# A change to a kernel

A Trainium2 kernel in raw Bass for eight cores. Each change is traced through the code before it is run; then its result is given, and at the end why.

## The inputs

From the reference program:

~~~python
kernel_name = 'mk_seq_preln_d1_jaxref_2048_0dc755'
~~~

The reference program's inputs, by name, type and shape, before any split over the cores:

~~~text
L0_attn_x: float32 [2, 4096, 2048]
L0_attn_wq: float32 [2048, 2048]
L0_attn_wk: float32 [2048, 512]
L0_attn_wv: float32 [2048, 512]
L0_attn_wo: float32 [2048, 2048]
L0_ffn_w_gate: float32 [8192, 2048]
L0_ffn_w_up: float32 [8192, 2048]
L0_ffn_w_down: float32 [2048, 8192]
~~~

## The kernel

This version passes the check below. Parts that the changes do not touch are left out, as marked.

~~~python
import numpy as np
from contextlib import ExitStack
import concourse.bass as bass
import concourse.mybir as mybir
from concourse.bass_utils import run_bass_kernel_spmd
from concourse.alu_op_type import AluOpType as OP
F32 = mybir.dt.float32
BF16 = mybir.dt.bfloat16
I32 = mybir.dt.int32
AF = mybir.ActivationFunctionType
AX = mybir.AxisListType.X
B, T, DM = 2, 4096, 2048
H, KVH, HD = 16, 4, 128
NREP = H // KVH
CH = 512
NCH = T // CH
KCH = DM // 128
SCALE = float(1.0 / np.sqrt(np.float32(HD)))
NEG = -1.0e30
EPS = 1e-5
FI = 8192
NTOK = 1024
NT = NTOK // 128
def build_nc():
    nc = bass.Bass("TRN2", target_bir_lowering=False)
    ctx = ExitStack()
    TE, VE, SE, SY, GP = nc.tensor, nc.vector, nc.scalar, nc.sync, nc.gpsimd
    def dram(name, shape, dt, kind):
        return nc.dram_tensor(name, shape, dt, kind=kind).ap()
    d_xq = dram("xq_rows", [NTOK, DM], F32, "ExternalInput")
    d_xkv = dram("x_kv", [T, DM], F32, "ExternalInput")
    d_xT = dram("x_cols", [40, 128, 2048], F32, "ExternalInput")
    d_wq = dram("wq", [16, 128, 2048], F32, "ExternalInput")
    d_wk = dram("wk", [4, 128, 2048], F32, "ExternalInput")
    d_wv = dram("wv", [4, 128, 2048], F32, "ExternalInput")
    d_wo = dram("wo", [16, 128, 2048], F32, "ExternalInput")
    d_wg = dram("wg", [64, 128, 2048], F32, "ExternalInput")
    d_wu = dram("wu", [64, 128, 2048], F32, "ExternalInput")
    d_wd = dram("wd_blocks", [64, 128, 2048], F32, "ExternalInput")
    d_mask = dram("mask", [128, CH], BF16, "ExternalInput")
    d_ident = dram("ident", [128, 128], BF16, "ExternalInput")
    d_identf = dram("identf", [128, 128], F32, "ExternalInput")
    d_out = dram("out", [NTOK, DM], F32, "ExternalOutput")
    d_h = dram("h_spill", [FI // 128, 128, NTOK], F32, "Internal")
    d_rsp = dram("res_spill", [NTOK, DM], F32, "Internal")
    d_q = [dram(f"q_spill{x}", [H, 128, NTOK], BF16, "Internal") for x in "hl"]
    d_k = [dram(f"k_spill{x}", [KVH, 128, T], BF16, "Internal") for x in "hl"]
    d_v = [dram(f"v_spill{x}", [KVH, 128, T // 128, HD], BF16, "Internal") for x in "hl"]
    d_o = [dram(f"o_spill{x}", [NT, KVH, 128, NREP * 128], BF16, "Internal") for x in "hl"]
    def sem(name):
        return ctx.enter_context(nc.semaphore(name))
    def sb(stack, name, shape, dt):
        return stack.enter_context(nc.sbuf_tensor(name, shape, dt))
    def ps(stack, name, shape, dt):
        return stack.enter_context(nc.psum_tensor(name, shape, dt))
    pbar = sem("pbar")
    bars = [0]
    def barrier():
        bars[0] += 5
        TE.drain().then_inc(pbar, 1)
        VE.drain().then_inc(pbar, 1)
        SE.drain().then_inc(pbar, 1)
        GP.drain().then_inc(pbar, 1)
        SY.drain().then_inc(pbar, 1)
        TE.wait_ge(pbar, bars[0])
        VE.wait_ge(pbar, bars[0])
        SE.wait_ge(pbar, bars[0])
        GP.wait_ge(pbar, bars[0])
        SY.wait_ge(pbar, bars[0])
    ident_s = sb(ctx, "ident_s", [128, 128], BF16)
    identf_s = sb(ctx, "identf_s", [128, 128], F32)
    eps_s = sb(ctx, "eps_s", [128, 1], F32)
    wacc = sb(ctx, "wacc", [128, 240], F32)
    wsml = sb(ctx, "wsml", [128, 16], F32)
    fin = sb(ctx, "fin", [128, 16], F32)
    s_cst, s_eps = sem("cst"), sem("eps")
    abs_src = [d[i] for d in (d_wg, d_wu, d_wd) for i in range(64)]
    ABS_N = 144
    ABS_V = 2 * (len(abs_src) - ABS_N)
    abs_in = [sem("abs_in0"), sem("abs_in1")]
    abs_done = sem("abs_done")
    def abs_load(a, buf):
        SE.dma_start(out=buf[:, (a % 2) * 2048:(a % 2 + 1) * 2048],
                     in_=abs_src[a]).then_inc(abs_in[a % 2], 16)
    def abs_sum(a, buf, end):
        sl = buf[:, (a % 2) * 2048:(a % 2 + 1) * 2048]
        SE.wait_ge(abs_in[a % 2], 16 * (a // 2 + 1))
        SE.activation(sl, sl, AF.Abs, accum_out=wacc[:, a:a + 1]).then_inc(abs_done, 1)
        if a + 2 < end:
            SE.wait_ge(abs_done, a + 1)
            abs_load(a + 2, buf)
    ABS_P = 80
    NCI = 10
    groups = [(ci, gi) for ci in range(NCI) for gi in range(16 if ci < 2 else 8)]
    NG = len(groups)
    first_group = [groups.index((ci, 0)) for ci in range(NCI)] + [NG]
    tiles_in = [[] for _ in range(NG)]
    loads_in = [[] for _ in range(NG)]
    blocks_in = [[] for _ in range(NG)]
    spread_after = {}
    for ci in range(1, NCI):
        f = first_group[ci - 1]
        at = 5 if ci == 1 else f
        spread_after[at] = ci
        for t in range(4):
            tiles_in[1 + t if ci == 1 else f - 4 + t].append(4 * ci + t)
            loads_in[at + (0, 0, 3, 4)[t]].append(4 * ci + t)
            blocks_in[at + (2, 3, 5, 6)[t]].append(4 * ci + t)
    def stage_p():
        st = ExitStack()
        x_sb = sb(st, "x_sb", [128, DM], F32)
        xt = sb(st, "xt", [128, 2 * 2048], F32)
        lnt = [[sb(st, f"lnt{x}0", [128, KCH * CH], BF16)] for x in "hl"]
        first_rows = ExitStack()
        x_first = sb(first_rows, "x_first", [128, 4 * DM], F32)
        first_rows.close()
        for x in range(2):
            lnt[x].append(sb(st, f"lnt{'hl'[x]}1", [128, KCH * CH], BF16))
        first_cols = ExitStack()
        xt_first = sb(first_cols, "xt_first", [128, 2 * 2048], F32)
        first_cols.close()
        wk = [sb(st, f"wk{x}", [128, KCH * 512], BF16) for x in "hl"]
        wv = [sb(st, f"wv{x}", [128, KCH * 512], BF16) for x in "hl"]
        wf = sb(st, "wf", [128, 3 * 2048], F32)
        wq = [sb(st, f"wq{x}", [128, 2 * 2048], BF16) for x in "hl"]
        og = [sb(st, f"og{x}", [128, 2 * 512], BF16) for x in "hl"]
        mean_b = sb(st, "mean_b", [128, 512], F32)
        bn6 = sb(st, "bn6", [128, 2 * 24], F32)
        bn2 = sb(st, "bn2", [128, 2 * 40], F32)
        std = sb(st, "std", [128, 40], F32)
        rst = sb(st, "rst", [128, 40], F32)
        pb = [ps(st, f"pb{i}", [128, 512], F32) for i in range(4)]
        mb = [ps(st, f"mb{i}", [128, 512], F32) for i in range(2)]
        rb = [ps(st, f"rb{i}", [128, 512], F32) for i in range(2)]
        x_in = [sem("x_in0"), sem("x_in1")]
        xf_in = [sem(f"xf_in{i}") for i in range(4)]
        x_free, ln_var, ln_std, ln_rst = sem("x_free"), sem("ln_var"), sem("ln_std"), sem("ln_rst")
        m_turned, m_copied = sem("m_turned"), sem("m_copied")
        t_in = [sem("t_in0"), sem("t_in1")]
        tf_in = [sem("tf_in0"), sem("tf_in1")]
        y_first = sem("y_first")
        y_sub, y_mul, y_hi, y_lo = sem("y_sub"), sem("y_mul"), sem("y_hi"), sem("y_lo")
        w_in = [sem(f"w_in{i}") for i in range(3)]
        w_hi, w_lo = sem("w_hi"), sem("w_lo")
        g_done, p_hi, p_lo = sem("g_done"), sem("p_hi"), sem("p_lo")
        o_st = [sem(f"o_st{i}") for i in range(2)]
        items = []
        item_of_q = {}
        for gq in range(32):
            item_of_q[gq] = len(items)
            items.append(("q", gq))
            if 13 <= gq < 21:
                items.append(("kv", gq - 13))
        kv_items_done = max(i for i, x in enumerate(items) if x[0] == "kv") + 1
        def items_for(gq):
            if gq >= 32:
                return []
            i = item_of_q[gq]
            return [i, i + 1] if 13 <= gq < 21 else [i]
        def item_dst(i, x):
            kind, n = items[i]
            if kind == "q":
                return wq[x][:, (n % 2) * 2048:(n % 2 + 1) * 2048]
            w = (wk, wv)[n // 4][x]
            return w[:, (n % 4) * 2048:(n % 4 + 1) * 2048]
        def item_src(i):
            return wf[:, (i % 3) * 2048:(i % 3 + 1) * 2048]
        def tile_rows(j):
            return d_xq[j * 128:(j + 1) * 128, :] if j < 8 else d_xkv[(j - 8) * 128:(j - 7) * 128, :]
        def sync():
            def load_x(j):
                if j < 4:
                    SY.dma_start(out=x_first[:, j * DM:(j + 1) * DM],
                                 in_=tile_rows(j)).then_inc(xf_in[j], 16)
                    return
                for e in (2 * j, 2 * j + 1):
                    if e >= 10:
                        SY.wait_ge(x_free, e - 9)
                    SY.dma_start(out=x_sb[:, (e % 2) * 1024:(e % 2 + 1) * 1024],
                                 in_=tile_rows(j)[:, (e % 2) * 1024:(e % 2 + 1) * 1024]
                                 ).then_inc(x_in[e % 2], 16)
            def load_t(n):
                if n in (2, 3):
                    SY.dma_start(out=block_src(n), in_=d_xT[n]).then_inc(tf_in[n - 2], 16)
                    return
                if n >= 4:
                    SY.wait_ge(y_lo, n - 1 if n >= 6 else n - 3)
                SY.dma_start(out=block_src(n), in_=d_xT[n]).then_inc(t_in[n % 2], 16)
            def load_w(i):
                kind, n = items[i]
                if i >= 3:
                    SY.wait_ge(w_lo, i - 2)
                src = d_wq[n % 16] if kind == "q" else (d_wk, d_wv)[n // 4][n % 4]
                SY.dma_start(out=item_src(i), in_=src).then_inc(w_in[i % 3], 16)
            def store(g):
                ci, gi = groups[g]
                SY.wait_ge(p_lo, g + 1)
                for x in range(2):
                    if ci < 2:
                        dst = d_q[x][gi, :, ci * 512:(ci + 1) * 512]
                    elif gi < 4:
                        dst = d_k[x][gi, :, (ci - 2) * 512:(ci - 1) * 512]
                    else:
                        dst = d_v[x][:, :, (ci - 2) * 4 + gi - 4, :].rearrange("g p c -> p g c")
                    src = og[x][:, (g % 2) * 512:(g % 2 + 1) * 512]
                    if ci >= 2 and gi >= 4:
                        src = src.rearrange("p (g c) -> p g c", g=KVH)
                    SY.dma_start(out=dst, in_=src).then_inc(o_st[g % 2], 16)
            load_x(0)
            load_x(1)
            SY.dma_start(out=identf_s[:, :], in_=d_identf).then_inc(s_cst, 16)
            SY.dma_start(out=ident_s[:, :], in_=d_ident).then_inc(s_cst, 16)
            load_x(2)
            load_x(3)
            load_t(0)
            load_w(0)
            for n in range(1, 4):
                load_t(n)
            load_w(1)
            load_w(2)
            load_x(4)
            for g in range(NG):
                if g >= 1:
                    store(g - 1)
                for i in items_for(g + 3):
                    load_w(i)
                for n in loads_in[g]:
                    load_t(n)
                if g + 1 < NG:
                    for j in tiles_in[g + 1]:
                        if j > 4:
                            load_x(j)
            store(NG - 1)
            for i in range(2):
                SY.wait_ge(o_st[i], 32 * (NG // 2))
        def tensor():
            def spread(j):
                ci, t = divmod(j, 4)
                TE.wait_ge(ln_rst, j + 1)
                if t == 0 and ci >= 2:
                    TE.wait_ge(m_copied, ci - 1)
                    TE.wait_ge(y_mul, 4 * (ci - 1))
                c = slice(t * 128, (t + 1) * 128)
                TE.transpose(mb[ci % 2][:, c], bn2[:, 2 * j:2 * j + 1].to_broadcast([128, 128]),
                             identf_s[:, :])
                TE.transpose(rb[ci % 2][:, c], rst[:, j:j + 1].to_broadcast([128, 128]),
                             identf_s[:, :]).then_inc(m_turned, 1)
            TE.wait_ge(s_cst, 32)
            for j in range(4):
                spread(j)
            for g, (ci, gi) in enumerate(groups):
                if ci < 2:
                    TE.wait_ge(w_lo, item_of_q[g] + 1)
                elif g == 32:
                    TE.wait_ge(w_lo, kv_items_done)
                if g >= 4:
                    TE.wait_ge(p_lo, g - 3)
                xh, xl = lnt[0][ci % 2], lnt[1][ci % 2]
                out = pb[g % 4][:, :]
                for k in range(KCH):
                    a, z = (k == 0), (k == KCH - 1)
                    ks = slice(k * 512, (k + 1) * 512)
                    if gi == 0 and k % 4 == 0:
                        TE.wait_ge(y_lo, 4 * ci + k // 4 + 1)
                    if gi < 4 or ci < 2:
                        if ci < 2:
                            c = (g % 2) * 2048 + k * 128
                            wh, wl = wq[0][:, c:c + 128], wq[1][:, c:c + 128]
                        else:
                            c = k * 512 + gi * 128
                            wh, wl = wk[0][:, c:c + 128], wk[1][:, c:c + 128]
                        TE.matmul(out, wh, xh[:, ks], start=a, stop=False)
                        TE.matmul(out, wh, xl[:, ks], start=False, stop=False)
                        t = TE.matmul(out, wl, xh[:, ks], start=False, stop=z)
                    else:
                        c = k * 512 + (gi - 4) * 128
                        TE.matmul(out, xh[:, c:c + 128], wv[0][:, ks], start=a, stop=False)
                        TE.matmul(out, xh[:, c:c + 128], wv[1][:, ks], start=False, stop=False)
                        t = TE.matmul(out, xl[:, c:c + 128], wv[0][:, ks], start=False, stop=z)
                t.then_inc(g_done, 1)
                if g in spread_after:
                    for t in range(4):
                        spread(4 * spread_after[g] + t)
        def block_dst(n, x):
            ci, q = divmod(n, 4)
            return lnt[x][ci % 2][:, q * 2048:(q + 1) * 2048]
        def block_src(n):
            if n in (2, 3):
                return xt_first[:, (n - 2) * 2048:(n - 1) * 2048]
            return xt[:, (n % 2) * 2048:(n % 2 + 1) * 2048]
        def by_token(ap):
            return ap.rearrange("p (k c) -> p k c", k=4)
        def scalar():
            def root(j):
                SE.wait_ge(ln_var, j + 1)
                SE.activation(std[:, j:j + 1], bn2[:, 2 * j + 1:2 * j + 2], AF.Sqrt,
                              bias=eps_s[:, 0:1], scale=1.0).then_inc(ln_std, 1)
            def mean_copy(ci):
                SE.wait_ge(m_turned, 4 * (ci + 1))
                if ci >= 1:
                    SE.wait_ge(y_sub, 4 * ci - 1)
                SE.copy(mean_b[:, :], mb[ci % 2][:, :]).then_inc(m_copied, 1)
            def block_hi(n):
                ci = n // 4
                SE.wait_ge(y_mul, n + 1)
                if n % 4 == 0 and ci >= 2:
                    SE.wait_ge(g_done, first_group[ci - 1])
                SE.copy(block_dst(n, 0), block_src(n)).then_inc(y_hi, 1)
            def weight_hi(i):
                kind, n = items[i]
                SE.wait_ge(w_in[i % 3], 16 * (i // 3 + 1))
                if kind == "q" and n >= 2:
                    SE.wait_ge(g_done, n - 1)
                SE.copy(item_dst(i, 0), item_src(i)).then_inc(w_hi, 1)
            SE.wait_ge(s_eps, 1)
            abs_first = first_group[2]
            abs_next = 0
            for j in range(4):
                root(j)
            mean_copy(0)
            weight_hi(0)
            block_hi(0)
            for n in range(1, 4):
                block_hi(n)
            for g in range(NG):
                for i in items_for(g + 1):
                    weight_hi(i)
                for j in tiles_in[g]:
                    root(j)
                if g >= 1 and g - 1 in spread_after:
                    mean_copy(spread_after[g - 1])
                if g == abs_first:
                    SE.wait_ge(w_lo, len(items))
                    abs_load(0, wf)
                    abs_load(1, wf)
                if g > abs_first and abs_next < ABS_P:
                    abs_sum(abs_next, wf, ABS_P)
                    abs_next += 1
                for n in blocks_in[g]:
                    block_hi(n)
                SE.wait_ge(g_done, g + 1)
                if g >= 2:
                    SE.wait_ge(o_st[g % 2], 32 * (g // 2))
                SE.copy(og[0][:, (g % 2) * 512:(g % 2 + 1) * 512],
                        pb[g % 4][:, :]).then_inc(p_hi, 1)
                if g > abs_first and (g % 4 == 0 or g >= NG - 4) and abs_next < ABS_P:
                    abs_sum(abs_next, wf, ABS_P)
                    abs_next += 1
            assert abs_next == ABS_P
        def vector():
            def stats(j):
                c = 24 * (j % 2)
                for e in (2 * j, 2 * j + 1):
                    if j < 4:
                        VE.wait_ge(xf_in[j], 16)
                        x = x_first[:, j * DM:(j + 1) * DM]
                    else:
                        VE.wait_ge(x_in[e % 2], 16 * (e // 2 - 3))
                        x = x_sb[:, :]
                    for k in (2 * (e % 2), 2 * (e % 2) + 1):
                        t = VE.bn_stats(bn6[:, c + 6 * k:c + 6 * (k + 1)],
                                        x[:, 512 * k:512 * (k + 1)])
                    if j >= 4:
                        t.then_inc(x_free, 1)
                VE.drain()
                VE.bn_aggr(bn2[:, 2 * j:2 * j + 2], bn6[:, c:c + 24]).then_inc(ln_var, 1)
                VE.wait_ge(ln_std, j + 1)
                VE.reciprocal(rst[:, j:j + 1], std[:, j:j + 1]).then_inc(ln_rst, 1)
            def first_sub():
                VE.wait_ge(t_in[0], 16)
                VE.wait_ge(m_copied, 1)
                x = by_token(block_src(0))
                VE.tensor_tensor(x, x, mean_b[:, :].unsqueeze(1).to_broadcast([128, 4, 512]),
                                 op=OP.subtract).then_inc(y_first, 1)
            def block_mul(n):
                ci = n // 4
                if n == 0:
                    VE.wait_ge(y_first, 1)
                else:
                    VE.wait_ge(y_sub, n)
                if n % 4 == 0:
                    VE.wait_ge(m_turned, 4 * (ci + 1))
                x = by_token(block_src(n))
                VE.tensor_tensor(x, x, rb[ci % 2][:, :].unsqueeze(1).to_broadcast([128, 4, 512]),
                                 op=OP.mult).then_inc(y_mul, 1)
            def block_lo(n):
                VE.wait_ge(y_hi, n + 1)
                VE.tensor_tensor(block_dst(n, 1), block_src(n), block_dst(n, 0),
                                 op=OP.subtract).then_inc(y_lo, 1)
            def weight_lo(i):
                VE.wait_ge(w_hi, i + 1)
                VE.tensor_tensor(item_dst(i, 1), item_src(i), item_dst(i, 0),
                                 op=OP.subtract).then_inc(w_lo, 1)
            VE.memset(eps_s[:, :], EPS).then_inc(s_eps, 1)
            for j in range(4):
                stats(j)
            first_sub()
            block_mul(0)
            weight_lo(0)
            block_lo(0)
            block_mul(1)
            block_mul(2)
            block_lo(1)
            block_mul(3)
            block_lo(2)
            block_lo(3)
            for g in range(NG):
                for i in items_for(g + 1):
                    weight_lo(i)
                for j in tiles_in[g]:
                    stats(j)
                for n in blocks_in[g]:
                    block_mul(n)
                    block_lo(n)
                VE.wait_ge(p_hi, g + 1)
                c = slice((g % 2) * 512, (g % 2 + 1) * 512)
                VE.tensor_tensor(og[1][:, c], pb[g % 4][:, :], og[0][:, c],
                                 op=OP.subtract).then_inc(p_lo, 1)
        def gpsimd():
            for n in range(1, 4 * NCI):
                ci = n // 4
                if n in (2, 3):
                    GP.wait_ge(tf_in[n - 2], 16)
                else:
                    GP.wait_ge(t_in[n % 2], 16 * (n // 2 if n >= 4 else 1))
                if n % 4 == 0 or n == 1:
                    GP.wait_ge(m_copied, ci + 1)
                x = by_token(block_src(n))
                GP.tensor_tensor(x, x, mean_b[:, :].unsqueeze(1).to_broadcast([128, 4, 512]),
                                 op=OP.subtract).then_inc(y_sub, 1)
        sync()
        tensor()
        vector()
        scalar()
        gpsimd()
        barrier()
        st.close()
    tile_order = (7, 0, 6, 1, 5, 2, 4, 3)
    units = [(g, i) for g in range(KVH) for i in tile_order]
    steps = [(u, g, i, c) for u, (g, i) in enumerate(units) for c in range(i + 1)]
    NS = len(steps)
    first_step, last_step = {}, {}
    for s, (u, g, i, c) in enumerate(steps):
        first_step.setdefault(u, s)
        last_step[u] = s
    GSTEPS = NS // KVH
    LE, LT = 8, 10
    RING = 11
    def stage_a():
        st = ExitStack()
        s_ring = sb(st, "s_ring", [128, RING * 2048], F32)
        kb = [[sb(st, f"kb{x}{i}", [128, T], BF16) for i in range(2)] for x in "hl"]
        vb = [[sb(st, f"vb{x}{i}", [128, T], BF16) for i in range(2)] for x in "hl"]
        mask_s = sb(st, "mask_s", [128, CH], BF16)
        qb = [sb(st, f"qb{x}", [128, 3 * 512], BF16) for x in "hl"]
        pt = [sb(st, f"pt{x}", [128, 4 * 512], BF16) for x in "hl"]
        of = sb(st, "of", [128, 512], F32)
        rb = sb(st, "rb", [128, 512], F32)
        ob = [sb(st, f"ob{x}", [128, 2 * 512], BF16) for x in "hl"]
        ab = sb(st, "ab2", [128, 2 * 2048], F32)
        av = sb(st, "av", [128, 3 * 1024], F32)
        cm = sb(st, "cm", [128, 16 * 4], F32)
        nb = sb(st, "nb", [128, 2 * 4], F32)
        dn = sb(st, "dn", [128, 2 * 32], F32)
        ds = sb(st, "ds", [128, 4], F32)
        rd = sb(st, "rd", [128, 2 * 4], F32)
        sp = [ps(st, f"sp{i}", [128, 512], F32) for i in range(3)]
        tp = [ps(st, f"tp{i}", [128, 512], F32) for i in range(2)]
        op = [ps(st, f"op{i}", [128, 512], F32) for i in range(2)]
        rp = ps(st, "rp", [128, 512], F32)
        av_in = [sem(f"av_in{i}") for i in range(3)]
        av_done = sem("av_done")
        kv_in = [sem("kv_in0"), sem("kv_in1")]
        q_in = [sem(f"q_in{i}") for i in range(3)]
        s_done, s_cp, s_nb, s_x = sem("s_done"), sem("s_cp"), sem("s_nb"), sem("s_x")
        a_t, a_hi, a_lo, a_v = sem("a_t"), sem("a_hi"), sem("a_lo"), sem("a_v")
        s_rd, s_r, s_rb, s_of = sem("s_rd"), sem("s_r"), sem("s_rb"), sem("s_of")
        s_oh, s_ol = sem("s_oh"), sem("s_ol")
        st_o = [sem("st_o0"), sem("st_o1")]
        END = NS + LT + 3
        def half_tile(h):
            return av[:, (h % 3) * 1024:(h % 3 + 1) * 1024]
        def ring(s, r):
            o = (s % RING) * 2048 + r * 512
            return s_ring[:, o:o + 512]
        def sync():
            def load_kv(g):
                if g >= 2:
                    SY.wait_ge(a_v, 4 * GSTEPS * (g - 1))
                for x in range(2):
                    SY.dma_start(out=kb[x][g % 2][:, :], in_=d_k[x][g]).then_inc(kv_in[g % 2], 16)
                for x in range(2):
                    SY.dma_start(out=vb[x][g % 2][:, :].rearrange("p (k c) -> p k c", c=128),
                                 in_=d_v[x][g]).then_inc(kv_in[g % 2], 16)
            def load_q(u):
                g, i = units[u]
                if u >= 3:
                    SY.wait_ge(s_done, 4 * (last_step[u - 3] + 1))
                for x in range(2):
                    SY.dma_start(out=qb[x][:, (u % 3) * 512:(u % 3 + 1) * 512].rearrange(
                                     "p (h c) -> p h c", h=4),
                                 in_=d_q[x][4 * g:4 * g + 4, :, i * 128:(i + 1) * 128].rearrange(
                                     "h p c -> p h c")).then_inc(q_in[u % 3], 16)
            def store_o(u):
                g, i = units[u]
                SY.wait_ge(s_ol, u + 1)
                for x in range(2):
                    SY.dma_start(out=d_o[x][i, g], in_=ob[x][:, (u % 2) * 512:(u % 2 + 1) * 512]
                                 ).then_inc(st_o[u % 2], 16)
            def load_half(h):
                if h >= 3:
                    SY.wait_ge(av_done, h - 2)
                SY.dma_start(out=half_tile(h),
                             in_=abs_src[ABS_N + h // 2][:, (h % 2) * 1024:(h % 2 + 1) * 1024]
                             ).then_inc(av_in[h % 3], 16)
            load_q(0)
            SY.dma_start(out=mask_s[:, :], in_=d_mask).then_inc(s_cst, 16)
            load_kv(0)
            load_q(1)
            load_kv(1)
            load_q(2)
            for h in range(3):
                load_half(h)
            next_half = 3
            for n in range(END + 1):
                if n >= 4 and n % 3 != 0 and next_half < ABS_V:
                    load_half(next_half)
                    next_half += 1
                for u in range(len(units)):
                    if u >= 3 and n == last_step[u - 3] + 1:
                        load_q(u)
                    if n == last_step[u] + LT + 3:
                        store_o(u)
                for g in range(2, KVH):
                    if n == GSTEPS * (g - 1) + LT + 2:
                        load_kv(g)
            assert next_half == ABS_V
            SY.wait_ge(st_o[0], 32 * 16)
            SY.wait_ge(st_o[1], 32 * 16)
        def tensor():
            def scores(s, r):
                u, g, i, c = steps[s]
                e = 4 * s + r
                if r == 0 and c == 0:
                    TE.wait_ge(q_in[u % 3], 32 * (u // 3 + 1))
                    if s % GSTEPS == 0:
                        TE.wait_ge(kv_in[g % 2], 64 * (g // 2 + 1))
                if e >= 3:
                    TE.wait_ge(s_cp, e - 2)
                qc = slice((u % 3) * 512 + r * 128, (u % 3) * 512 + (r + 1) * 128)
                kc = slice(c * 512, (c + 1) * 512)
                kh, kl = kb[0][g % 2][:, kc], kb[1][g % 2][:, kc]
                out = sp[e % 3][:, :]
                if c == i:
                    TE.matmul(out, ident_s[:, :], mask_s[:, :], start=True, stop=False)
                TE.matmul(out, qb[0][:, qc], kh, start=(c < i), stop=False)
                TE.matmul(out, qb[0][:, qc], kl, start=False, stop=False)
                TE.matmul(out, qb[1][:, qc], kh, start=False, stop=True).then_inc(s_done, 1)
            def turn(s, r):
                e = 4 * s + r
                if r == 0:
                    TE.wait_ge(s_x, 4 * (s + 1))
                if e >= 2:
                    TE.wait_ge(a_lo, e - 1)
                for h in range(4):
                    o = (s % RING) * 2048 + h * 512 + r * 128
                    t = TE.transpose(tp[e % 2][:, h * 128:(h + 1) * 128], s_ring[:, o:o + 128],
                                     identf_s[:, :])
                t.then_inc(a_t, 1)
            def values(e):
                s, r = divmod(e, 4)
                u, g, i, c = steps[s]
                TE.wait_ge(a_lo, e + 1)
                if c == 0 and r == 0 and u >= 2:
                    TE.wait_ge(s_of, u - 1)
                lo = 32 * r if c == i else 0
                vs = slice((c * 4 + r) * 128, (c * 4 + r + 1) * 128)
                vh, vl = vb[0][g % 2][:, vs], vb[1][g % 2][:, vs]
                pc = slice((e % 4) * 512, (e % 4 + 1) * 512)
                ph = pt[0][:, pc].rearrange("p (h c) -> p h c", h=4)[:, :, lo:]
                pl = pt[1][:, pc].rearrange("p (h c) -> p h c", h=4)[:, :, lo:]
                out = op[u % 2][:, :].rearrange("p (h c) -> p h c", h=4)[:, :, lo:]
                last = c == i and r == 3
                TE.matmul(out, vh, ph, start=(c == 0 and r == 0), stop=False)
                TE.matmul(out, vh, pl, start=False, stop=False)
                TE.matmul(out, vl, ph, start=False, stop=last).then_inc(a_v, 1)
                if last:
                    TE.wait_ge(s_rd, u + 1)
                    if u >= 1:
                        TE.wait_ge(s_rb, u)
                    for h in range(4):
                        k = (u % 2) * 4 + h
                        t = TE.transpose(rp[:, h * 128:(h + 1) * 128],
                                         rd[:, k:k + 1].to_broadcast([128, 128]), identf_s[:, :])
                    t.then_inc(s_r, 1)
            TE.wait_ge(s_cst, 48)
            for n in range(END):
                for r in range(4):
                    if n < NS:
                        scores(n, r)
                    if 0 <= n - LT < NS:
                        turn(n - LT, r)
                    e = 4 * (n - LT) + r - 2
                    if 0 <= e < 4 * NS:
                        values(e)
        def vector():
            def take(s, r):
                u, g, i, c = steps[s]
                e = 4 * s + r
                col = (s % 16) * 4 + r
                acc = cm[:, col:col + 1]
                VE.wait_ge(s_done, e + 1)
                if s >= RING and r == 0:
                    VE.wait_ge(a_t, 4 * (s - RING + 1))
                if c > 0:
                    VE.wait_ge(s_cp, e - 3)
                prev = (cm[:, ((s - 1) % 16) * 4 + r:((s - 1) % 16) * 4 + r + 1] if c > 0 else NEG)
                VE.tensor_scalar(ring(s, r), sp[e % 3][:, :], 1.0, prev, op0=OP.mult,
                                 op1=OP.max, accum_out=acc).then_inc(s_cp, 1)
            def p_low(e):
                c = slice((e % 4) * 512, (e % 4 + 1) * 512)
                VE.wait_ge(a_hi, e + 1)
                VE.tensor_tensor(pt[1][:, c], tp[e % 2][:, :], pt[0][:, c],
                                 op=OP.subtract).then_inc(a_lo, 1)
            def denom(u):
                n = units[u][1] + 1
                VE.wait_ge(s_x, 4 * (last_step[u] + 1))
                o = (u % 2) * 32
                VE.reduce_sum(ds[:, :], dn[:, o:o + 4 * n].rearrange("p (c h) -> p h c", h=4),
                              axis=AX)
                VE.drain()
                if u >= 2:
                    VE.wait_ge(s_r, u - 1)
                VE.reciprocal(rd[:, (u % 2) * 4:(u % 2 + 1) * 4], ds[:, :]).then_inc(s_rd, 1)
            def scale_o(u):
                VE.wait_ge(s_rb, u + 1)
                if u >= 1:
                    VE.wait_ge(s_ol, u)
                VE.tensor_tensor(of[:, :], op[u % 2][:, :], rb[:, :],
                                 op=OP.mult).then_inc(s_of, 1)
            def sum_half(h):
                VE.wait_ge(av_in[h % 3], 16 * (h // 3 + 1))
                VE.reduce_sum(wacc[:, ABS_N + h:ABS_N + h + 1], half_tile(h), axis=AX,
                              apply_absolute_value=True).then_inc(av_done, 1)
# ... lines 645 to 661 left out
            def expo(s, r):
                u, g, i, c = steps[s]
                SE.wait_ge(s_nb, u + 1)
                k = (u % 2) * 32 + c * 4 + r
                SE.activation(ring(s, r), ring(s, r), AF.Exp,
                              bias=nb[:, (u % 2) * 4 + r:(u % 2) * 4 + r + 1], scale=SCALE,
                              accum_out=dn[:, k:k + 1]).then_inc(s_x, 1)
            def p_high(e):
                SE.wait_ge(a_t, e + 1)
                if e >= 4:
                    SE.wait_ge(a_v, e - 3)
                SE.copy(pt[0][:, (e % 4) * 512:(e % 4 + 1) * 512],
                        tp[e % 2][:, :]).then_inc(a_hi, 1)
            def r_copy(u):
                SE.wait_ge(s_r, u + 1)
                if u >= 1:
                    SE.wait_ge(s_of, u)
                SE.copy(rb[:, :], rp[:, :]).then_inc(s_rb, 1)
            def o_high(u):
                SE.wait_ge(s_of, u + 1)
                if u >= 2:
                    SE.wait_ge(st_o[u % 2], 32 * (u // 2))
                SE.copy(ob[0][:, (u % 2) * 512:(u % 2 + 1) * 512], of[:, :]).then_inc(s_oh, 1)
# ... lines 685 to 704 left out
        def gpsimd():
            for n in range(END):
                for u in range(len(units)):
                    if n == last_step[u]:
                        s = last_step[u]
                        GP.wait_ge(s_cp, 4 * (s + 1))
                        if u >= 2:
                            GP.wait_ge(s_x, 4 * (last_step[u - 2] + 1))
                        GP.tensor_scalar(nb[:, (u % 2) * 4:(u % 2 + 1) * 4],
                                         cm[:, (s % 16) * 4:(s % 16 + 1) * 4], -SCALE, None,
                                         op0=OP.mult).then_inc(s_nb, 1)
                    if n == last_step[u] + LT + 2:
                        GP.wait_ge(s_oh, u + 1)
                        c = slice((u % 2) * 512, (u % 2 + 1) * 512)
                        GP.tensor_tensor(ob[1][:, c], of[:, :], ob[0][:, c],
                                         op=OP.subtract).then_inc(s_ol, 1)
# ... lines 721 to 750 left out
    NU = len(units_f)
    MAGIC = 12582912.0
    staged = []
    for n in range(32):
        staged.append(("o", n))
        if n >= 16:
            staged.append(("f", n - 16))
    staged += [("f", f) for f in range(16, 128)]
    staged += [("d", d) for d in range(64)]
    at_o = {n: m for m, (kind, n) in enumerate(staged) if kind == "o"}
    at_f = {n: m for m, (kind, n) in enumerate(staged) if kind == "f"}
    at_d = {n: m for m, (kind, n) in enumerate(staged) if kind == "d"}
    slot_of = [m % 3 if m < 48 else (3, 4, 0, 1, 2)[(m - 48) % 5] if m < 166 else (m - 165) % 3
               for m in range(len(staged))]
    fills, before_in_slot = [], []
    for m, s in enumerate(slot_of):
        fills.append(slot_of[:m + 1].count(s))
        before_in_slot.append(max([x for x in range(m) if slot_of[x] == s], default=None))
    def stage_f():
        st = ExitStack()
# ... lines 771 to 809 left out
        bank = [ps(st, f"fb{i}", [128, 512], F32) for i in range(6)]
# ... lines 811 to 830 left out
        ND = 64
# ... lines 832 to 836 left out
        def slot_ap(m):
            s = slot_of[m]
            t, c = (wf01, s) if s < 3 else (wf34, s - 3)
            return t[:, c * 2048:(c + 1) * 2048]
        def g_bank(u):
            return bank[(2, 4, 0)[u % 3]][:, :]
        def u_bank(u):
            return bank[(3, 5, 1)[u % 3]][:, :]
        def x1_block(i, ob):
            c = (i % 4) * DM + ob * 512
            return x1[i // 4][:, c:c + 512]
        def load(m):
            kind, n = staged[m]
# ... lines 850 to 855 left out
            elif kind == "d":
                src = d_wd[n]
            else:
                src = (d_wg, d_wu)[n // 4 % 2][n // 8 * 4 + n % 4]
            SY.dma_start(out=slot_ap(m), in_=src).then_inc(it_in[slot_of[m]], 16)
        def sync():
            def load_o(i):
                for x in range(2):
                    SY.dma_start(out=osb[i // 4][x][:, (i % 4) * 2048:(i % 4 + 1) * 2048].rearrange(
                                     "p (g c) -> p g c", g=KVH),
                                 in_=d_o[x][i].rearrange("g p c -> p g c")
                                 ).then_inc(ot_in[i // 4], 16)
            def load_x(i):
                SY.dma_start(out=x1[i // 4][:, (i % 4) * DM:(i % 4 + 1) * DM],
                             in_=d_xq[i * 128:(i + 1) * 128, :]).then_inc(r_in[i // 4], 16)
            def store_x1(p):
                half, ob = passes[p]
                for t in range(4):
                    i = half * 4 + t
                    SY.wait_ge(s_x1, 4 * p + t + 1)
                    SY.dma_start(out=d_rsp[i * 128:(i + 1) * 128, ob * 512:(ob + 1) * 512],
                                 in_=x1_block(i, ob)).then_inc(st_r[half], 16)
            def store_h(u):
                oc, half, it = units_f[u]
                SY.wait_ge(s_h, u + 1)
                SY.dma_start(out=d_h[oc * 4 + it, :, half * 512:(half + 1) * 512],
                             in_=hb[:, (u % 3) * 512:(u % 3 + 1) * 512]).then_inc(st_h[u % 3], 16)
# ... lines 883 to 907 left out
        def tensor():
# ... lines 909 to 929 left out
            def turn(i):
                TE.wait_ge(s_row, i + 1)
                for a in range(2):
                    if i >= 1:
                        TE.wait_ge(s_ev, 2 * (i - 1) + a + 1)
                    if i == 4:
                        TE.wait_ge(s_xb, 1)
                    for k in range(8):
                        c = (i % 2) * 2048 + (a * 8 + k) * 128
                        t = TE.transpose(tr[a][:, k * 128:(k + 1) * 128], xqr[:, c:c + 128],
                                         ident_s[:, :])
                    t.then_inc(s_t, 1)
            def spread(half):
                TE.wait_ge(s_xg, half + 1)
                TE.wait_ge(s_ev, 8 * half + 7)
                for t in range(4):
                    x = TE.transpose(trf[0][:, t * 128:(t + 1) * 128],
                                     s_gate[:, 4 * half + t:4 * half + t + 1].to_broadcast([128, 128]),
                                     identf_s[:, :])
                x.then_inc(s_xt, 1)
# ... lines 950 to 988 left out
        def first(m):
            kind, n = staged[m]
            SE.wait_ge(it_in[slot_of[m]], 16 * fills[m])
            if kind == "o":
                if n >= 2:
                    SE.wait_ge(o_mm, 4 * (n - 1))
                SE.copy(wo[0][:, (n % 2) * 2048:(n % 2 + 1) * 2048],
                        slot_ap(m)).then_inc(it_act, 1)
            else:
                e = n if kind == "f" else 128 + n
                if e >= 2:
                    SE.wait_ge(it_done, (at_f[e - 2] if e < 130 else at_d[e - 130]) + 1)
                half = wsml[:, 4 + n // 4 % 2:5 + n // 4 % 2] if kind == "f" else wsml[:, 6:7]
                SE.activation(sg3[:, (e % 2) * 2048:(e % 2 + 1) * 2048], slot_ap(m), AF.Sign,
                              bias=half, scale=1.0).then_inc(it_act, 1)
        def scalar():
            def root(half):
                SE.wait_ge(s_var, half + 1)
                SE.activation(s_std8[:, 4 * half:4 * half + 4], mean8[:, 4 * half:4 * half + 4, 1],
                              AF.Sqrt, bias=eps_s[:, 0:1], scale=1.0).then_inc(s_std, 1)
            def evict(i):
                if i == 4:
                    SE.wait_ge(o_mm, 128)
                for a in range(2):
                    SE.wait_ge(s_t, 2 * i + a + 1)
                    dst = xqt[i // 4][:, a * 4096:(a + 1) * 4096].rearrange("p (k c) -> p k c", k=8)
                    SE.copy(dst[:, :, (i % 4) * 128:(i % 4 + 1) * 128],
                            tr[a][:, :].rearrange("p (k c) -> p k c", k=8)).then_inc(s_ev, 1)
            def spread(half):
                SE.wait_ge(s_xt, half + 1)
                SE.copy(xsg[:, half * 512:(half + 1) * 512], trf[0][:, :]).then_inc(s_xb, 1)
            def silu(u):
                SE.wait_ge(s_tg, u + 1)
                c = slice((u % 3) * 512, (u % 3 + 1) * 512)
                SE.activation(tg[:, c], tg[:, c], AF.Silu).then_inc(s_sg, 1)
            def absolute(u):
                SE.wait_ge(s_h, u + 1)
                if u >= 2:
                    SE.wait_ge(s_hm, u - 1)
                SE.activation(h_abs[:, (u % 2) * 512:(u % 2 + 1) * 512],
                              hb[:, (u % 3) * 512:(u % 3 + 1) * 512], AF.Abs).then_inc(s_ab, 1)
# ... lines 1030 to 1055 left out
        def second(m):
# ... lines 1057 to 1062 left out
            elif kind == "d":
                if n >= 6:
                    VE.wait_ge(s_mm, 8 * (n - 5))
                VE.scalar_tensor_tensor(wd[:, (n % 6) * 2048:(n % 6 + 1) * 2048], slot_ap(m),
                                        wsml[:, 6:7], sg3[:, (n % 2) * 2048:(n % 2 + 1) * 2048],
                                        op0=OP.is_gt, op1=OP.min).then_inc(it_done, 1)
            else:
                oc, wi, kq = n // 8, n // 4 % 2, n % 4
                if n == 0:
# ... lines 1072 to 1080 left out
        def vector():
# ... lines 1082 to 1130 left out
            def quantise(i):
                x = x1[i // 4][:, (i % 4) * DM:(i % 4 + 1) * DM]
                if i % 4 == 0:
                    VE.wait_ge(st_r[i // 4], 256)
                VE.tensor_scalar(x, x, sm[:, 2 * i:2 * i + 1], s_quant[:, i:i + 1],
                                 op0=OP.subtract, op1=OP.mult)
                VE.drain()
                if i >= 2:
                    VE.wait_ge(s_t, 2 * (i - 1))
                VE.tensor_scalar(xqr[:, (i % 2) * 2048:(i % 2 + 1) * 2048], x, MAGIC, MAGIC,
                                 op0=OP.add, op1=OP.subtract).then_inc(s_row, 1)
            def gate(u):
                half = units_f[u][1]
                VE.wait_ge(s_g, u + 1)
                if u in (0, 4):
                    VE.wait_ge(s_xb, half + 1)
                VE.tensor_tensor(tg[:, (u % 3) * 512:(u % 3 + 1) * 512], g_bank(u),
                                 xsg[:, half * 512:(half + 1) * 512],
                                 op=OP.mult).then_inc(s_tg, 1)
            def hidden(u):
                c = slice((u % 3) * 512, (u % 3 + 1) * 512)
                VE.wait_ge(s_u, u + 1)
                VE.wait_ge(s_sg, u + 1)
                if u >= 3:
                    VE.wait_ge(st_h[u % 3], 16 * (u // 3))
                    VE.wait_ge(s_ab, u - 2)
                VE.tensor_tensor(hb[:, c], u_bank(u), tg[:, c], op=OP.mult).then_inc(s_h, 1)
            def largest(u):
                half = units_f[u][1]
                hm = hmx[:, half * 512:(half + 1) * 512]
                VE.wait_ge(s_ab, u + 1)
                if u == 0:
                    VE.wait_ge(s_z, 1)
                else:
                    VE.wait_ge(s_hm, u)
                VE.tensor_tensor(hm, hm, h_abs[:, (u % 2) * 512:(u % 2 + 1) * 512],
                                 op=OP.max).then_inc(s_hm, 1)
# ... lines 1168 to 1207 left out
        def gpsimd():
            GP.wait_ge(o_mm, 128)
            GP.memset(hmx[:, :], 0.0).then_inc(s_z, 1)
        dbank = bank + trf
        def hq_block(ic):
            t, c = hq_at[ic]
            return t[:, c:c + NTOK]
        def rows_cols(e):
            ob, t = divmod(e, 8)
            return slice(t * 128, (t + 1) * 128), slice(ob * 512, (ob + 1) * 512)
        def load_h(ic):
            if ic == 0:
                for i in range(3):
                    SE.wait_ge(st_h[i], 48)
            if ic == 4:
                for i in range(3):
                    SE.wait_ge(st_h[i], 16 * ((NU - i + 2) // 3))
            if ic >= 4:
                SE.wait_ge(s_hq, ic - 3)
            SE.dma_start(out=hf[:, (ic % 4) * NTOK:(ic % 4 + 1) * NTOK],
                         in_=d_h[ic]).then_inc(h_in[ic % 4], 16)
        def sync_down():
            def load_res(e):
                rows, cols = rows_cols(e)
                if e == 0:
                    SY.wait_ge(s_hq, 64)
                    SY.wait_ge(st_r[0], 256)
                    SY.wait_ge(st_r[1], 256)
                if e >= 8:
                    SY.wait_ge(st_o[e % 8], 16 * (e // 8))
                SY.dma_start(out=ro[:, (e % 8) * 512:(e % 8 + 1) * 512],
                             in_=d_rsp[rows, cols]).then_inc(ro_in[e % 8], 16)
            def store(e):
                rows, cols = rows_cols(e)
                SY.wait_ge(s_o, e + 1)
                SY.dma_start(out=d_out[rows, cols], in_=ro[:, (e % 8) * 512:(e % 8 + 1) * 512]
                             ).then_inc(st_o[e % 8], 16)
# ... lines 1245 to 1259 left out
        def tensor_down():
            TE.wait_ge(s_fin, 1)
            for t in range(8):
                x = TE.transpose(bank[t // 4][:, (t % 4) * 128:(t % 4 + 1) * 128],
                                 fin[:, 8 + t:9 + t].to_broadcast([128, 128]), identf_s[:, :])
            x.then_inc(s_rt, 1)
            for n in range(ND):
# ... lines 1267 to 1281 left out
        def scalar_down():
            SE.wait_ge(s_rt, 1)
            for a in range(2):
                SE.copy(rrb[:, a * 512:(a + 1) * 512], bank[a][:, :]).then_inc(s_rb, 1)
            for n in range(ND - 5):
                if n >= 1:
                    first(at_d[n + 5])
                if n < 15:
                    for ic in range(4 * n + 4, 4 * n + 8):
                        load_h(ic)
        def vector_down():
            def quantise(ic):
                h = hf[:, (ic % 4) * NTOK:(ic % 4 + 1) * NTOK]
                if ic % 2 == 1:
                    VE.wait_ge(s_pg, ic // 2 + 1)
                else:
                    VE.wait_ge(h_in[ic % 4], 16 * (ic // 4 + 1))
                    VE.tensor_tensor(h, h, rrb[:, :], op=OP.mult)
                    VE.drain()
                VE.tensor_scalar(hq_block(ic), h, MAGIC, MAGIC, op0=OP.add,
                                 op1=OP.subtract).then_inc(s_hq, 1)
            def finish(e):
                r = ro[:, (e % 8) * 512:(e % 8 + 1) * 512]
                VE.wait_ge(s_mm, 8 * 16 * (e // 8) + 120 + e % 8 + 1)
                VE.wait_ge(ro_in[e % 8], 16 * (e // 8 + 1))
                VE.scalar_tensor_tensor(r, dbank[e % 8][:, :], fin[:, e % 8:e % 8 + 1], r,
                                        op0=OP.mult, op1=OP.add).then_inc(s_o, 1)
# ... lines 1309 to 1322 left out
        def gpsimd_down():
            GP.wait_ge(s_rb, 2)
            for ic in range(1, 64, 2):
                h = hf[:, (ic % 4) * NTOK:(ic % 4 + 1) * NTOK]
                GP.wait_ge(h_in[ic % 4], 16 * (ic // 4 + 1))
                GP.tensor_tensor(h, h, rrb[:, :], op=OP.mult).then_inc(s_pg, 1)
# ... lines 1329 to 1345 left out
    ctx.close()
    return nc
def make_in_maps(L0_attn_x, L0_attn_wq, L0_attn_wk, L0_attn_wv, L0_attn_wo,
                 L0_ffn_w_gate, L0_ffn_w_up, L0_ffn_w_down):
    import ml_dtypes
    x = np.ascontiguousarray(np.asarray(L0_attn_x, dtype=np.float32))
    def blocks(w, rows, cols):
        w = np.asarray(w, dtype=np.float32)
        r, c = w.shape
        v = w.reshape(r // rows, rows // 128, 128, c // cols, cols)
        return np.ascontiguousarray(v.transpose(3, 0, 2, 1, 4)).reshape(-1, 128, rows // 128 * cols)
    wq = blocks(L0_attn_wq, DM, 128)
    wk = blocks(L0_attn_wk, 512, 512)
# ... lines 1359 to 1368 left out
    for c in range(8):
        b, j = c // 4, c % 4
        mask = np.where(kpos > qrow + j, np.float32(NEG), np.float32(0.0)).astype(ml_dtypes.bfloat16)
        in_maps.append({
            "xq_rows": np.ascontiguousarray(x[b, j::4]), "x_kv": x[b],
            "x_cols": np.concatenate([blocks(x[b, j::4].T, 512, 512), blocks(x[b].T, 512, 512)]),
# ... lines 1375 to 1377 left out
        })
    return in_maps
def assemble_out(results):
    out = np.empty((B, T, DM), dtype=np.float32)
    for c in range(8):
        b, j = c // 4, c % 4
        out[b, j::4] = results[c]["out"]
    return out
def kernel(**inputs):
    in_maps = make_in_maps(**inputs)
    nc = build_nc()
    res = run_bass_kernel_spmd(nc, in_maps, core_ids=list(range(8)))
    return assemble_out(res.results)
~~~

## The check

Each version is built for the chip and then run in the instruction-level simulator with its race detector on. The run must end, and the outputs must be finite and agree with the reference within bounds. A version can fail by a data race, a semaphore race, a deadlock, NaN or inf, wrong values, a read of memory that it has not written, or a refusal by the build. The simulator fills memory that was never written with NaN and refuses most reads of bytes that still belong to an earlier tile. The race detector takes semaphore waits and drains, with what follows from them, as order. Queue order serves between TensorE's matmuls and transposes, except in the row-tile case below; on another engine it does not order a compute instruction's write after an earlier compute instruction's read, whatever the distance. It also counts as data races, when nothing orders them, two engines on one PSUM bank and 32-partition quadrant, reads included; two matmuls from different row tiles of one tiling mode into one bank and quadrant; and two Pool instructions in which different Q7 cores both read or both write the same 16 partitions, the cores being counted from each operand's start partition. A wait on an engine's compute instruction covers its earlier compute instructions. Most reads of SBUF or PSUM bytes last written under another tensor's name are refused, padding included.

## Change 1, to the kernel above

~~~diff
--- before.py
+++ after.py
@@ -144,19 +144,20 @@
         w_hi, w_lo = sem("w_hi"), sem("w_lo")
         g_done, p_hi, p_lo = sem("g_done"), sem("p_hi"), sem("p_lo")
         o_st = [sem(f"o_st{i}") for i in range(2)]
+        kv_with = (6, 10, 14, 17, 21, 24, 26, 28)
         items = []
         item_of_q = {}
         for gq in range(32):
             item_of_q[gq] = len(items)
             items.append(("q", gq))
-            if 13 <= gq < 21:
-                items.append(("kv", gq - 13))
+            if gq in kv_with:
+                items.append(("kv", kv_with.index(gq)))
         kv_items_done = max(i for i, x in enumerate(items) if x[0] == "kv") + 1
         def items_for(gq):
             if gq >= 32:
                 return []
             i = item_of_q[gq]
-            return [i, i + 1] if 13 <= gq < 21 else [i]
+            return [i, i + 1] if gq in kv_with else [i]
         def item_dst(i, x):
             kind, n = items[i]
             if kind == "q":
@@ -298,7 +299,7 @@
             def mean_copy(ci):
                 SE.wait_ge(m_turned, 4 * (ci + 1))
                 if ci >= 1:
-                    SE.wait_ge(y_sub, 4 * ci - 1)
+                    SE.wait_ge(y_sub, 4 * ci - 2)
                 SE.copy(mean_b[:, :], mb[ci % 2][:, :]).then_inc(m_copied, 1)
             def block_hi(n):
                 ci = n // 4
@@ -366,18 +367,19 @@
                 VE.bn_aggr(bn2[:, 2 * j:2 * j + 2], bn6[:, c:c + 24]).then_inc(ln_var, 1)
                 VE.wait_ge(ln_std, j + 1)
                 VE.reciprocal(rst[:, j:j + 1], std[:, j:j + 1]).then_inc(ln_rst, 1)
-            def first_sub():
-                VE.wait_ge(t_in[0], 16)
-                VE.wait_ge(m_copied, 1)
-                x = by_token(block_src(0))
-                VE.tensor_tensor(x, x, mean_b[:, :].unsqueeze(1).to_broadcast([128, 4, 512]),
+            def first_sub(n):
+                VE.wait_ge(t_in[n], 16)
+                if n == 0:
+                    VE.wait_ge(m_copied, 1)
+                x = by_token(block_src(n))
+                VE.tensor_tensor(x, x, mb[0][:, :].unsqueeze(1).to_broadcast([128, 4, 512]),
                                  op=OP.subtract).then_inc(y_first, 1)
             def block_mul(n):
                 ci = n // 4
-                if n == 0:
-                    VE.wait_ge(y_first, 1)
+                if n < 2:
+                    VE.wait_ge(y_first, n + 1)
                 else:
-                    VE.wait_ge(y_sub, n)
+                    VE.wait_ge(y_sub, n - 1)
                 if n % 4 == 0:
                     VE.wait_ge(m_turned, 4 * (ci + 1))
                 x = by_token(block_src(n))
@@ -394,9 +396,10 @@
             VE.memset(eps_s[:, :], EPS).then_inc(s_eps, 1)
             for j in range(4):
                 stats(j)
-            first_sub()
+            first_sub(0)
             block_mul(0)
             weight_lo(0)
+            first_sub(1)
             block_lo(0)
             block_mul(1)
             block_mul(2)
@@ -417,13 +420,13 @@
                 VE.tensor_tensor(og[1][:, c], pb[g % 4][:, :], og[0][:, c],
                                  op=OP.subtract).then_inc(p_lo, 1)
         def gpsimd():
-            for n in range(1, 4 * NCI):
+            for n in range(2, 4 * NCI):
                 ci = n // 4
                 if n in (2, 3):
                     GP.wait_ge(tf_in[n - 2], 16)
                 else:
                     GP.wait_ge(t_in[n % 2], 16 * (n // 2 if n >= 4 else 1))
-                if n % 4 == 0 or n == 1:
+                if n % 4 == 0 or n == 2:
                     GP.wait_ge(m_copied, ci + 1)
                 x = by_token(block_src(n))
                 GP.tensor_tensor(x, x, mean_b[:, :].unsqueeze(1).to_broadcast([128, 4, 512]),
~~~

### Trace

1. The diff, hunk by hunk.
- Hunk 1: the eight "kv" items follow q items 6, 10, 14, 17, 21, 24, 26, 28 instead of 13 to 20; touches `items`, `item_of_q`, `kv_items_done`, `wf` slots, `w_in`, `w_hi`, `w_lo`, writes of `wk`, `wv`.
- Hunk 2: `mean_copy` waits `y_sub >= 4*ci - 2`.
- Hunk 3: `first_sub(n)` reads PSUM `mb[0]` instead of `mean_b`; `block_mul` waits `y_first >= n+1` for n < 2, else `y_sub >= n-1`.
- Hunk 4: VectorE adds `first_sub(1)` after `weight_lo(0)`.
- Hunk 5: GpSimd starts at n = 2, with the `m_copied` wait there.

2. The count of `y_sub`. GpSimd handles n = 2..39, so block n brings the count to n-1. `block_mul(2)` waits 1, `block_mul(20)` 19, `block_mul(39)` 38, the final value. `mean_copy(1)` waits 2 (block 3), `mean_copy(9)` waits 34 (block 35, the last reader of chunk 8's `mean_b`). VectorE no longer reads `mean_b`. GpSimd's first read follows `m_copied >= 1` at n = 2. The counts agree.

3. `t_in`. Loads 0 and 1 bring `t_in[0]` and `t_in[1]` to 16, which `first_sub(0)` and `first_sub(1)` take. Can load 5 meet the wait for 16? `load_t(5)` waits `y_lo >= 2`; `block_lo(1)` follows `y_hi >= 2`, `y_mul >= 2`, `y_first >= 2`. It comes later. GpSimd waits 32 at n = 4 and 5, as before. `block_mul(1)` reads what `first_sub(1)` wrote, behind `y_first >= 2`.

4. The new PSUM operand. `first_sub` has one SBUF input, one PSUM input, an SBUF output; the Trainium skill, PSUM — Partial Sum Buffer, allows VectorE one tensor input from PSUM. `mb[0]` is written by `spread(0..3)`; `mean_copy(0)` waits `m_turned >= 4`, reads it and raises `m_copied` to 1; `first_sub(0)` waits for that. So both VectorE reads follow TensorE's writes and ScalarE's read of that bank. The same page warns that two readers on one bank and quadrant collide; `VE.wait_ge(m_copied, 1)` prevents it. The next write is `spread(8)`, behind `y_mul >= 4`, a later VectorE instruction than `first_sub(1)`. ScalarE's next read, `mean_copy(2)`, follows `m_turned >= 12`. Values match: `mean_b` was an fp32 copy of `mb[0]`.

5. Does `first_sub(1)` block? It waits on a load that SyncE issues with no wait before it. `block_hi(0)` needs `y_mul >= 1`, issued earlier. No cycle at the start.

6. Item numbering. q0..q6 are items 0..6, kv0 is 7, q7 is 8, kv1 is 12, kv7 is 28 + 7 + 1 = 36, `kv_items_done` = 37, q31 is 39. TensorE waits `w_lo >= 37` at g = 32. SyncE, ScalarE and VectorE all walk `items_for` in rising order; the preloaded items 0, 1, 2 are still q0..q2. Slot reuse: `load_w(7)` waits `w_lo >= 5`, item 4 in slot 1; `load_w(39)` waits 37, item 36 in slot 0. Right.

7. Cycle through SyncE? At trip g = 3, `load_w(6)` waits `w_lo >= 4` and `load_w(7)` waits 5, item q4, done by ScalarE at the head of its trip 3 after `g_done >= 3`. ScalarE's trip 2 needs `o_st[0] >= 32`, from `store(0)` in SyncE's trip 1. At g = 4, `load_w(8)` waits item 5 at the head of ScalarE's trip 4; trip 3 needs `store(1)`, issued. With kv at 24, 26, 28: SyncE trip 23 loads q26 (32) and kv6 (33), waiting items 29 and 30 (q24, kv5), from ScalarE's trip 23, loaded in trip 21. No cycle there. What SyncE issues after these waits in the same trip, `load_x` for `tiles_in[g+1]`, is used one trip later.

8. What occupies the bytes of `wk`? `first_cols` allocates `xt_first` (2·2048·4 = 16 KiB) and closes; `wk[0]` (8192·2 = 16 KiB) is allocated next, and by the stack pattern takes that range. kv0 is now written earlier: `weight_hi(7)` at ScalarE's trip 5 writes `wk[0][:, 0:2048]`, bytes 0..4095, inside block 2. Accessors of block 2: the DMA, GpSimd's subtract, `block_mul(2)`, `block_hi(2)`, `block_lo(2)`. Is there order? ScalarE's trip 0 waits `g_done >= 1`; group 0 waits `y_lo >= 4` at k = 12, which covers `block_lo(2)` and `block_lo(3)`, and these follow `y_hi`, `y_mul`, `y_sub`. So ScalarE's own reads in `block_hi(2)` and `block_hi(3)` are covered through `y_hi`. `weight_lo(7)` writes `wk[1]` behind `w_hi >= 8`. Ordered. TensorE first reads `wk[0]` at g = 32, after all four pieces were written under its name.

9. `x_first` (32 KiB) lies under both `lnt[x][1]` buffers; `block_hi(4)` and `block_lo(4)` keep their places, and the chain `ln_var`, `ln_rst`, `m_turned`, `y_mul` is unchanged.

10. Interplay of the new kv places with tiles and blocks. `tiles_in` for ci = 1 is groups 1..4; `spread_after[5] = 1`; `loads_in` 5, 5, 8, 9; `blocks_in` 7, 8, 10, 11. SyncE trip 5: `load_w` of q8 (item 9) waits `w_lo >= 7`, q6 at trip 5's head, then loads blocks 4 and 5, used at trips 7 and 8. Trip 7 loads q10 (11) and kv1 (12), waiting item 9 (q8) at the head of trip 7 of ScalarE and VectorE, after `g_done >= 7`. Trip 8: `load_w(13)` waits `w_lo >= 11`, item 10 (q9), head of trip 8; `load_t(6)` waits `y_lo >= 5`, block 4 from trip 7. For ci = 2: tiles in groups 12..15, spread after 16, loads 16, 16, 19, 20, blocks 18, 19, 21, 22. SyncE trip 11 loads q14 (16) and kv2 (17), waiting item 14 (q12) at the head of trip 11, then `load_x(8)` for VectorE's trip 12. Trip 14 loads q17 (20), kv3 (21), waiting item 18 (q15) from trip 14's head; trip 13 of VectorE needs tile 9, loaded in SyncE trip 12. Each wait points to work whose inputs were already issued.

11. `mean_copy(1)` at ScalarE's trip 6 needs `y_sub >= 2`, long met. `abs_load` at g = 32 waits `w_lo >= 40`, the same length of `items`. `wq` halves: `weight_hi` still waits `g_done >= n-1` by q index. No tensor is added, so no space sum is due. Later stages are partly left out and untouched.

12. Weighing. No fault was found: the renumbered counts match, no cycle forms, the alias under `wk[0]` is ordered through `y_lo >= 4` and `g_done`. The riskiest new access is VectorE's read of `mb[0]` in `first_sub`, closed against ScalarE by `VE.wait_ge(m_copied, 1)` and against TensorE's rewrite by `TE.wait_ge(y_mul, 4 * (ci - 1))`. The version should pass.

Verdict before the run: it passes the check (chance of passing: 90 in 100).

### Result

The version passed the check. It also gave the right result on a Trainium2 chip.

## Why change 1 passed

A near version failed with a data race:

~~~text
PsumBankConflict: PSUM bank conflict (core 0): DVE READ(mb0) and the earlier Activation READ(mb0) both use PSUM bank 4, partitions 0-31, and nothing orders them: the earlier instruction is Activation instruction #5 and engine DVE is only synchronized with Activation instructions through #4.
Prior Instruction I-6402 : ACT TensorCopy out=[dt.float32@mean_b_set:[[512, 128], [1, 512]]] in=[dt.float32@mb0_set:[[512, 128], [1, 512]]]  update:S[m_copied]++1
Current Instruction I-5587 : DVE TensorTensor out=[dt.float32@xt_set:[[4096, 128], [1, 2048]]] in=[dt.float32@xt_set:[[4096, 128], [1, 2048]], dt.float32@mb0_set:[[512, 128], [0, 4], [1, 512]]] op=AluOpType.subtract  update:S[y_first]++1
~~~

From that version to this one:

~~~diff
--- before.py
+++ after.py
@@ -371,5 +371,5 @@
                 VE.wait_ge(t_in[n], 16)
                 if n == 0:
-                    VE.wait_ge(m_turned, 4)
+                    VE.wait_ge(m_copied, 1)
                 x = by_token(block_src(n))
                 VE.tensor_tensor(x, x, mb[0][:, :].unsqueeze(1).to_broadcast([128, 4, 512]),
~~~

The version holds because the riskiest new access is ordered. `first_sub` now reads PSUM `mb[0]` on VectorE, and `mean_copy(0)` reads the same bank on ScalarE. The deciding rule comes from the Trainium skill, PSUM — Partial Sum Buffer: two engines on one bank and quadrant collide, reads against reads included. The message applies the same rule.

`VE.wait_ge(m_copied, 1)` places `first_sub(0)` after `SE.copy(mean_b[:, :], mb[ci % 2][:, :])`, and `first_sub(1)` comes after that wait on the same queue. Since `mean_copy(0)` waits `m_turned >= 4`, TensorE's writes are covered too. The passing kernel has this wait as well, where it ordered the read of `mean_b` after its write.

The near version waits `m_turned >= 4` instead. That orders VectorE after TensorE only, and releases both readers at once. Its message names the pair: I-6402, the copy from `mb0` that raises `m_copied`, and I-5587, the subtract that raises `y_first`, on bank 4, partitions 0-31. Synchronisation "through #4" likely means the four `root` calls seen through `ln_std`. The near version on a chip: not run.

The renumbered `y_sub` waits also agree: block n brings the count to n-1, so `4 * ci - 2` is the last block of the previous chunk.

The trace in hindsight. The forecast was right. Step 4 decided it: it named the two readers of `mb[0]`, the bank rule and `VE.wait_ge(m_copied, 1)`, the line that the near version lacks. Step 8 rested on a guess about the allocator, "by the stack pattern", for `wk[0]` lying over `xt_first`; the order it found through `y_lo >= 4` and `g_done` holds whether or not the guess is right. Step 11 set the left-out later stages aside as untouched. The pass settles that the new kv places form no cycle in steps 7 and 10, and the chip run gave the right result.

To carry over. When a read is moved from an SBUF copy to the PSUM tensor it was copied from, check that it is ordered after the other engine's read of that bank, not just after TensorE's write.
